# A change to a kernel

A Trainium2 kernel in Tile. Each change is traced through the code before it is run; then its result is given, and at the end why.

## The kernel

This version passes the check below.

~~~python
from contextlib import ExitStack
import concourse.bass as bass
import concourse.tile as tile
from concourse import mybir
from concourse.masks import make_identity
from concourse._compat import with_exitstack
F32 = mybir.dt.float32
F32R = mybir.dt.float32r
BF16 = mybir.dt.bfloat16
I32 = mybir.dt.int32
U16 = mybir.dt.uint16
AF = mybir.ActivationFunctionType
ALU = mybir.AluOpType
AX = mybir.AxisListType
P = 128
HEADS = 8
HD = 32
GROUP = 4
N_KINDS = 4
EPS = 1e-5
SLOPE = 0.2
NEG_INF = -9000000000000000.0
MASKED = -1e30
MIXED = (0, 1, 4, 5)
BY_BLOCKS = {7: (0, 1), 0: (4, 5)}
def by_blocks(t):
    return BY_BLOCKS.get(t, MIXED)
def place_of(h):
    return (h // 2 % 2) * P + (h // 4) * 2 * HD + (h % 2) * HD
FLOOR = 1e28
def by_chunk(place):
    return place.rearrange("p (c n) -> p c n", n=P)
@with_exitstack
def gnn_kernel(
    ctx: ExitStack,
    tc: tile.TileContext,
    x: bass.AP,
    adj: bass.AP,
    wq: bass.AP,
    bq: bass.AP,
    wk: bass.AP,
    bk: bass.AP,
    wv: bass.AP,
    bv: bass.AP,
    wo: bass.AP,
    bo: bass.AP,
    a_0: bass.AP,
    a_1: bass.AP,
    a_2: bass.AP,
    a_3: bass.AP,
    out: bass.AP,
):
    nc = tc.nc
    B, N, D = x.shape
    NT = N // P
    NC = D // P
    SCALE = HD ** (-0.5)
    HALF = 512
    NB = P // HD
    LAG = NT + 1
    LEAD = NT + 1
    KEY_STEPS = (6, 9, 10, 13, 16, 20, 22, 24)
    KEPT = LAG + 1
    const = ctx.enter_context(tc.tile_pool(name="const", bufs=1))
    graph = ctx.enter_context(tc.tile_pool(name="graph", bufs=2))
    keys = ctx.enter_context(tc.tile_pool(name="keys", bufs=1))
    work = ctx.enter_context(tc.tile_pool(name="work", bufs=2))
    ptp = ctx.enter_context(tc.tile_pool(name="ptp", bufs=7))
    dram = ctx.enter_context(tc.tile_pool(name="dram", bufs=2, space=bass.MemoryType.DRAM))
    small = ctx.enter_context(tc.tile_pool(name="small", bufs=4))
    ps_s = ctx.enter_context(tc.tile_pool(name="ps_s", bufs=1, space=bass.MemoryType.PSUM))
    ps_tr = ctx.enter_context(tc.tile_pool(name="ps_tr", bufs=2, space=bass.MemoryType.PSUM))
    ps_acc = ctx.enter_context(tc.tile_pool(name="ps_acc", bufs=2, space=bass.MemoryType.PSUM))
    banks = [ps_acc.tile([P, 2, D], F32, tag=f"acc{i}", name=f"acc{i}", bufs=1) for i in range(2)]
    sums_place, brief, early, late = (banks[i // 2][:, i % 2, :] for i in range(4))
    sides = [ps_s.tile([P, N], F32, tag=f"s{i}", name=f"s{i}") for i in range(2)]
    ident = const.tile([P, P], F32, name="ident")
    make_identity(nc, ident)
    less_half = const.tile([P, 1], F32, name="less_half")
    nc.vector.memset(less_half, -0.5)
    bq_t = const.tile([P, NC], F32, name="bq_t")
    bk_t = const.tile([P, NC], F32, name="bk_t")
    a_t = const.tile([P, NC, N_KINDS], F32, name="a_t")
    bv_t = const.tile([P, D], F32, name="bv_t")
    bo_t = const.tile([P, D], F32, name="bo_t")
    def load_biases():
        with nc.allow_non_contiguous_dma(reason="a few hundred elements, once"):
            nc.sync.dma_start(out=bq_t, in_=bq.rearrange("(c p) -> p c", p=P))
            nc.sync.dma_start(out=bk_t, in_=bk.rearrange("(c p) -> p c", p=P))
            for k, a in enumerate((a_0, a_1, a_2, a_3)):
                nc.sync.dma_start(out=a_t[:, :, k], in_=a.rearrange("(c p) o -> p (c o)", p=P))
        for i in range(2):
            nc.sync.dma_start(
                out=bv_t[:, i * P : (i + 1) * P].rearrange("p (r d) -> p r d", r=2),
                in_=bv.rearrange("(r i d) -> i r d", i=2, r=2)[i].partition_broadcast(P),
            )
        nc.sync.dma_start(out=bo_t, in_=bo.partition_broadcast(P))
    weight_rows = {}
    def load_weights():
        for w, name in ((wq, "wqT"), (wk, "wkT"), (wv, "wvT"), (wo, "woT")):
            weight_rows[name] = work.tile([P, NC, D], F32, tag="p", name=f"{name}_rows", bufs=4)
            nc.sync.dma_start(out=weight_rows[name], in_=w.rearrange("(c p) f -> p c f", p=P))
    def transposed_weight(name, copy=nc.vector.tensor_copy):
        rows = weight_rows[name]
        wt = const.tile([P, NC, D], F32, name=name)
        tr = ps_tr.tile([P, 4, P], F32, tag="tr", name=f"{name}_tr")
        for fc in range(NC):
            for oc in range(NC):
                nc.tensor.transpose(tr[:, fc * NC + oc, :], rows[:, oc, fc * P : (fc + 1) * P], ident)
        if name == "wvT":
            for fc in range(NC):
                nc.vector.tensor_copy(
                    wt[:, fc].rearrange("p (i r d) -> p r i d", i=2, r=2),
                    tr[:, fc * NC : (fc + 1) * NC].rearrange("p r (i d) -> p r i d", i=2),
                )
        else:
            copy(wt.rearrange("p c f -> p (c f)"), tr.rearrange("p c f -> p (c f)"))
        return wt
    def norm_of(mv):
        g = nc.gpsimd
        n = mv.shape[1]
        def place(name, dtype=F32):
            if n <= 4:
                return small.tile([P, 4], dtype, tag=name, name=name)[:, :n]
            places.append(name)
            return many[:, len(places) * n - n : len(places) * n].bitcast(dtype)
        places = []
        if n > 4:
            many = work.tile([P, D], F32, tag="wide", name="many", bufs=1)
        ve = place("ve")
        g.tensor_scalar(ve, mv[:, :, 1], EPS, None, ALU.add)
        r = place("r")
        g.tensor_tensor(r, ve, less_half.to_broadcast([P, n]), ALU.pow)
        shift = place("shift")
        g.tensor_tensor(shift, mv[:, :, 0], r, ALU.mult)
        g.tensor_scalar(shift, shift, -1.0, None, ALU.mult)
        return r, shift
    def stats_place(n):
        if n > 4:
            return work.tile([P, n, nc.vector.BN_AGGR_DIM], F32, tag="h0", name="mv", bufs=1)
        return small.tile([P, 4, nc.vector.BN_AGGR_DIM], F32, tag="mv", name="mv")[:, :n, :]
    def stats_of(xt, mv):
        st = small.tile([P, nc.vector.BN_STATS_DIM], F32, tag="bnst")
        nc.vector.bn_stats(out=st, in_=xt)
        nc.vector.bn_aggr(out=mv, in_=st)
    qds, kds, vs, keysets, weights = {}, {}, {}, {}, {}
    class Piece:
        def __init__(self, b, first, n=1):
            self.b, self.first, self.n = b, first, n
            self.cols = slice(first * P, (first + n) * P)
            self.projected, self.halved, self.queries = [], [], []
            self.tags = ("xin", "h0", "hT", "halves", "hTm") if n == 1 else ("pT", "pT", "pT", "p", "blocks")
        def buffer(self, i, shape, dtype=F32):
            tag = self.tags[i]
            if tag == "pT":
                return ptp.tile(shape, dtype, tag=tag, name=tag)
            bufs = {"p": 4, "blocks": 3, "halves": 2 if self.n == 1 else 4, "qt": 2, "xin": 2}.get(tag, 1)
            return work.tile(shape, dtype, tag=tag, name=tag, bufs=bufs)
        def load(self, queue=nc.gpsimd):
            self.x = self.buffer(0, [P, self.n, D])
            queue.dma_start(
                out=self.x, in_=x[self.b, self.cols, :].rearrange("(t p) d -> p t d", p=P)
            )
        def stats(self):
            mv = stats_place(self.n)
            for t in range(self.n):
                stats_of(self.x[:, t, :], mv[:, t, :])
            self.norm = norm_of(mv)
        def normed(self):
            r, shift = self.norm
            self.h = self.buffer(1, [P, self.n, D])
            for t in range(self.n):
                nc.scalar.activation(
                    self.h[:, t, :], self.x[:, t, :], AF.Relu,
                    bias=shift[:, t : t + 1], scale=r[:, t : t + 1],
                )
        def turn(self):
            self.hT = self.buffer(2, [P, NC, self.n * P])
            self.hTm = self.buffer(4, [P, NC, self.n * P])
            for c in range(NC):
                if self.n > 1:
                    tr = ps_tr.tile([P, self.n, P], F32, tag="tr", name="trn0")
                elif c == 0:
                    tr = by_chunk(late)
                for t in range(self.n):
                    nc.tensor.transpose(
                        tr[:, c if self.n == 1 else t, :], self.h[:, t, c * P : (c + 1) * P], ident
                    )
                if self.n > 1:
                    nc.scalar.copy(self.hT[:, c, :], tr.rearrange("p t n -> p (t n)"))
                    nc.vector.tensor_copy(
                        self.hTm[:, c, :].rearrange("p (t k b) -> p t k b", t=self.n, b=NB),
                        tr.rearrange("p t (b k) -> p t k b", b=NB),
                    )
            self.h_ps = tr
        def turned(self):
            nc.scalar.copy(self.hT, self.h_ps)
            nc.scalar.copy(
                self.hTm.rearrange("p c (k b) -> p c k b", b=NB),
                self.h_ps.rearrange("p c (b k) -> p c k b", b=NB),
            )
        def project(self, which, oc):
            wT, bias = ((weights["wkT"], bk_t), (weights["wqT"], bq_t))[which]
            b, w = self.b, self.n * P
            if b not in kds:
                kds[b] = dram.tile([NC, P, 2, N], F32, tag="kd", name=f"kd_{b}")
            if b not in qds and which == 1:
                qds[b] = dram.tile([NT, NC, P, 2, 2, P], F32, tag="qd", name=f"qd_{b}")
            if self.n > 1:
                ps = ps_tr.tile([P, w], F32, tag="tr", name="proj")
            else:
                ps = (brief, early)[which][:, oc * P : (oc + 1) * P]
            for fc in range(NC):
                nc.tensor.matmul(
                    ps,
                    lhsT=wT[:, fc, oc * P : (oc + 1) * P],
                    rhs=(self.hT, self.hTm)[which][:, fc, :],
                    start=(fc == 0),
                    stop=(fc == NC - 1),
                )
            self.projected.append((which, oc, ps, bias))
        def high(self):
            which, oc, ps, bias = self.projected.pop(0)
            halves = self.buffer(3, [P, 2 * self.n * P], F32R)
            order = "p (w t n) -> p w t n" if which == 0 else "p (t w n) -> p w t n"
            parts = halves.rearrange(order, w=2, n=P)
            ps = ps.rearrange("p (t n) -> p t n", n=P)
            nc.scalar.activation(parts[:, 0], ps, AF.Identity, bias=bias[:, oc : oc + 1])
            self.halved.append((which, oc, ps, bias, halves, parts))
        def split(self):
            which, oc, ps, bias, halves, parts = self.halved.pop(0)
            nc.vector.scalar_tensor_tensor(
                parts[:, 1], ps, bias[:, oc : oc + 1], parts[:, 0].bitcast(F32), ALU.add, ALU.subtract
            )
            halves = halves.bitcast(F32)
            if which == 0:
                self.write_keys(oc, halves, nc.sync)
            elif self.n > 1:
                to = qds[self.b][self.first : self.first + self.n, oc]
                for twice in range(2):
                    (nc.sync, nc.scalar)[twice].dma_start(
                        out=to[:, :, twice].rearrange("t p w n -> p t (w n)"),
                        in_=halves.rearrange("p (t x) -> p t x", t=self.n),
                    )
            else:
                self.queries.append((oc, halves))
        def raised(self, which):
            self.full = work.tile([P, NC, P], F32, tag="wide", name="full", bufs=1)
            for _ in range(NC):
                _, oc, ps, bias = self.projected.pop(0)
                nc.scalar.activation(self.full[:, oc], ps, AF.Identity, bias=bias[:, oc : oc + 1])
        def halve(self, which):
            halves = self.buffer(3, [P, NC, 2, P], F32R)
            nc.gpsimd.tensor_copy(halves[:, :, 0], self.full)
            nc.gpsimd.tensor_tensor(halves[:, :, 1], self.full, halves[:, :, 0].bitcast(F32), ALU.subtract)
            places = [(oc, halves[:, oc].bitcast(F32).rearrange("p w n -> p (w n)")) for oc in range(NC)]
            if which == 0:
                for oc, place in places:
                    self.write_keys(oc, place, nc.gpsimd)
            else:
                self.queries = places
        def write_queries(self):
            for oc, halves in self.queries:
                nc.gpsimd.dma_start(
                    out=qds[self.b][self.first, oc].rearrange("p u w n -> p u (w n)"),
                    in_=halves.unsqueeze(1).to_broadcast([P, 2, 2 * P]),
                )
        def write_keys(self, oc, halves, queue):
            queue.dma_start(
                out=kds[self.b][oc, :, :, self.cols],
                in_=halves.rearrange("p (w n) -> p w n", w=2),
            )
        def values(self):
            b = self.b
            if b not in vs:
                vs[b] = graph.tile([P, NT, D], F32, tag="v", name=f"v_{b}")
            for t in range(self.n):
                ps = late if self.n == 1 else ps_tr.tile([P, D], F32, tag="tr", name="vproj")
                self.vproj = ps
                for i, hT in enumerate((self.hTm, self.hT)):
                    for fc in range(NC):
                        nc.tensor.matmul(
                            ps[:, i * P : (i + 1) * P],
                            lhsT=hT[:, fc, t * P : (t + 1) * P],
                            rhs=weights["wvT"][:, fc, i * P : (i + 1) * P],
                            start=(fc == 0),
                            stop=(fc == NC - 1),
                        )
                if self.n > 1:
                    self.biased(t)
        def biased(self, t=0):
            nc.vector.tensor_tensor(vs[self.b][:, self.first + t, :], self.vproj, bv_t, ALU.add)
    def load_key(b, h):
        kt = keys.tile([P, N], F32R, tag=f"k{h}", name=f"k{h}_{b}")
        c, r = divmod(h, GROUP)
        nc.sync.dma_start(
            out=kt.bitcast(F32),
            in_=kds[b][c, r * HD : (r + 1) * HD]
            .rearrange("d w n -> (d w) n").unsqueeze(1).to_broadcast([2 * HD, 2, N]),
        )
        keysets.setdefault(b, {})[h] = kt
    def mixed(rows):
        return rows.rearrange("(b k) n -> k b n", b=NB)
    def in_order(rows):
        return rows.rearrange("(k b) n -> b k n", b=NB)
    def blocks_of(p):
        blocks = work.tile([P, NB, NT, HD], F32, tag="blocks", bufs=3)
        nc.vector.transpose(blocks.rearrange("p b j q -> p j b q"), p)
        return blocks.rearrange("p b j q -> p b (j q)")
    def placed(blocks, pT):
        for a in range(NB):
            nc.sync.dma_start(
                out=pT[:, a * NT * HD : (a + 1) * NT * HD], in_=blocks[a * HD : (a + 1) * HD]
            )
        return pT.rearrange("p (a j q) -> p j a q", a=NB, j=NT)
    h1s, x1ds, masks = {}, {}, {}
    h1T = const.tile([P, NC, N], F32, name="h1T")
    mirror = const.tile([P, NT // 2, NT // 2, P], F32, name="mirror")
    def mirrored(t, first, end):
        half = NT // 2
        if t >= half:
            return [mirror[:, first - t - 1 : end - t - 1, t - half, :]]
        places = []
        for j in range(first, min(end, half)):
            row, at = (half - 1, t) if j == half - 1 else (half - 2, t + j - 1)
            places.append(mirror[:, row, at : at + 1, :])
        if end > half:
            places.append(mirror[:, t, max(first, half) - half : end - half, :])
        return places
    def mirrored_block(t, j):
        return mirrored(t, j, j + 1)[0][:, 0, :]
    kinds_seen = const.tile([P, B * NT], F32, name="kinds_seen")
    class Attend:
        def __init__(self, b, t):
            self.b, self.t = b, t
            self.rows = slice(t * P, (t + 1) * P)
            self.probs, self.turned = {}, {}
            self.second = (1, 3, 5, 7) if b * NT + t < LAG else (4, 6)
        def load_queries(self):
            self.qt = work.tile([P, HEADS, P], F32R, tag="qt")
            q = qds[self.b][self.t].rearrange("c (r d) u w n -> (d u w) (c r) n", d=HD)
            nc.sync.dma_start(out=self.qt.bitcast(F32), in_=q)
        def load(self):
            self.adj = work.tile([P, N], I32, tag="adj", bufs=1)
            (nc.gpsimd if self.b + self.t else nc.sync).dma_start(
                out=self.adj, in_=mixed(adj[self.b, self.rows, :])
            )
        def load_nodes(self):
            self.xb = work.tile([P, D], F32, tag="xb", bufs=1)
            nc.gpsimd.dma_start(out=self.xb, in_=mixed(x[self.b, self.rows, :]))
        def mask(self):
            nc.gpsimd.tensor_scalar(self.neg, self.adj, 0.0, MASKED, ALU.is_equal, ALU.mult)
            self.sums = small.tile([P, HEADS], F32, tag="sums")
        def add_bias(self):
            nc.gpsimd.tensor_tensor(self.xb, self.xb, bo_t, ALU.add)
        def flag(self):
            i = self.b * NT + self.t
            self.neg = work.tile([P, N], BF16, tag="neg", bufs=KEPT)
            masks[self.b, self.t] = self.neg
            nc.scalar.activation(
                self.neg, self.adj, AF.Square, bias=less_half, accum_out=kinds_seen[:, i : i + 1]
            )
        def scores(self, h):
            self.ps = sides[h in self.second]
            for nh in range(N // HALF):
                cols = slice(nh * HALF, (nh + 1) * HALF)
                nc.tensor.matmul(
                    self.ps[:, cols],
                    lhsT=self.qt[:, h, :],
                    rhs=keysets[self.b][h][:, cols],
                    start=True,
                    stop=True,
                )
        def softmax_max(self, h):
            p = work.tile([P, N], F32, tag="p", bufs=4)
            nmx = small.tile([P, 1], F32, tag="nmx")
            nc.vector.tensor_tensor_reduce(
                out=p, in0=sides[h in self.second], in1=self.neg, scale=-SCALE, scalar=FLOOR,
                op0=ALU.add, op1=ALU.min, accum_out=nmx,
            )
            self.probs[h] = (p, nmx)
        def softmax_exp(self, h):
            p, nmx = self.probs[h]
            to, of = p, p
            if (h in MIXED) != (h in by_blocks(self.t)):
                was = p
                p = work.tile([P, N], F32, tag="p", bufs=4)
                orders = "p (j q b) -> p j b q", "p (j b q) -> p j b q"
                if h not in MIXED:
                    orders = "p (j b q) -> p j q b", "p (j q b) -> p j q b"
                to, of = (a.rearrange(order, b=NB, q=HD) for a, order in zip((p, was), orders))
                self.probs[h] = p, nmx
            nc.scalar.activation(to, of, AF.Exp, bias=nmx, scale=-1.0, accum_out=self.sums[:, h : h + 1])
        def turn(self, h, half):
            if half == 0:
                self.turned[h] = ptp.tile([P, NT, P], F32, tag="pT", name="pT")
            copy = nc.vector.tensor_copy if h in MIXED else nc.scalar.copy
            turn_half(self.probs[h][0], self.turned[h], half, copy)
        def turn_blocks(self, h):
            self.blocks = blocks_of(self.probs[h][0])
        def place_blocks(self, h):
            self.turned[h] = placed(self.blocks, ptp.tile([P, N], F32, tag="pT", name="pT"))
        def reciprocals(self):
            rec = small.tile([P, HEADS], F32, tag="rec")
            nc.vector.tensor_scalar(rec, self.sums, 1e-30, None, ALU.max)
            nc.vector.reciprocal(rec, rec)
            self.wide = work.tile([P, HEADS, HD], F32, tag="wide", bufs=1)
            nc.gpsimd.tensor_copy(self.wide, rec.unsqueeze(2).to_broadcast([P, HEADS, HD]))
        def turn_reciprocals(self):
            self.rec_ps = by_chunk(brief)
            for g in range(NC):
                heads = self.wide[:, g * GROUP : (g + 1) * GROUP, :]
                nc.tensor.transpose(self.rec_ps[:, g, :], heads.rearrange("p g d -> p (g d)"), ident)
        def turned_reciprocals(self):
            self.recT = work.tile([P, NC, P], F32, tag="x1b", bufs=1)
            nc.scalar.copy(self.recT, self.rec_ps)
        def combine(self, g):
            for j in range(NT):
                for r in range(GROUP):
                    h = g * GROUP + r
                    nc.tensor.matmul(
                        sums_place[r * HD : (r + 1) * HD, g * P : (g + 1) * P],
                        lhsT=vs[self.b][:, j, place_of(h) : place_of(h) + HD],
                        rhs=self.turned[h][:, j],
                        start=(j == 0),
                        stop=(j == NT - 1),
                    )
        def combined(self):
            self.oT = work.tile([P, NC, P], F32, tag="h0", bufs=1)
            nc.vector.tensor_tensor(self.oT, by_chunk(sums_place), self.recT, ALU.mult)
        def output(self):
            self.y = brief
            for g in range(NC):
                nc.tensor.matmul(
                    self.y, lhsT=self.oT[:, g, :], rhs=weights["woT"][:, g, :], start=(g == 0), stop=(g == NC - 1)
                )
        def residual(self):
            self.x1 = work.tile([P, D], F32, tag="x1", bufs=1)
            nc.vector.tensor_tensor(self.x1, self.y, self.xb, ALU.add)
        def keep(self):
            if self.t == 0:
                x1ds[self.b] = dram.tile([N, D], F32, tag=f"x1d{self.b}", name=f"x1d_{self.b}", bufs=1)
            nc.sync.dma_start(out=x1ds[self.b][self.rows, :], in_=self.x1)
        def normed(self):
            if self.t == 0:
                h1s[self.b] = graph.tile([P, NT, D], F32, tag="h1", name=f"h1_{self.b}")
            r, shift = self.norm
            nc.scalar.activation(
                h1s[self.b][:, self.t, :], self.x1, AF.Relu, bias=shift[:, 0:1], scale=r[:, 0:1]
            )
        def turn_normed(self):
            tr = by_chunk(brief)
            for c in range(NC):
                nc.tensor.transpose(tr[:, c, :], h1s[self.b][:, self.t, c * P : (c + 1) * P], ident)
            self.h1_ps = tr
        def turned_normed(self):
            nc.scalar.copy(
                h1T[:, :, self.rows].rearrange("p c (b k) -> p c b k", b=NB),
                self.h1_ps.rearrange("p c (k b) -> p c b k", b=NB),
            )
    def norms(tile_0, piece):
        both = [(a, x) for a, x in ((tile_0, tile_0 and tile_0.x1), (piece, piece and piece.x[:, 0, :])) if a]
        if both:
            mv = stats_place(len(both))
            for i, (_, xt) in enumerate(both):
                stats_of(xt, mv[:, i, :])
            r, shift = norm_of(mv)
            for i, (a, _) in enumerate(both):
                a.norm = r[:, i : i + 1], shift[:, i : i + 1]
    def turn_half(p, pT, half, copy=nc.scalar.copy):
        tr = ps_tr.tile([P, 4, P], F32, tag="tr", name="trp")
        for j in range(4):
            jj = half * 4 + j
            nc.tensor.transpose(tr[:, j, :], p[:, jj * P : (jj + 1) * P], ident)
        copy(pT[:, half * 4 : half * 4 + 4, :], tr)
    class Edges:
        def __init__(self, b, t, last=False):
            self.b, self.t, self.last = b, t, last
            self.rows = slice(t * P, (t + 1) * P)
            self.side = sides[t % 2 if last else 1]
            self.tags = {"sel": ("p", 4), "pT1": ("pT", 7)} if last else {}
            if last and t % 2:
                self.tags |= {"ha": ("hT", 1), "x1b": ("x1", 1), "h0": ("xb", 1)}
            self.sums = (late if t % 2 else sums_place) if last else early
        def buffer(self, tag, shape):
            tag, bufs = self.tags.get(tag, (tag, 1))
            return (ptp if tag in ("pT", "pT1") else work).tile(shape, F32, tag=tag, name=tag, bufs=bufs)
        def prepare(self):
            self.ha = self.buffer("ha", [P, NC, P])
            for c in range(NC):
                nc.gpsimd.tensor_scalar(
                    self.ha[:, c].rearrange("p (k b) -> p k b", b=NB),
                    h1T[:, c, self.rows].rearrange("p (b k) -> p k b", b=NB),
                    a_t[:, c, 0:1], 0.0, ALU.mult, ALU.add,
                )
        def score(self, nh):
            first, end = nh * NT // 2, (nh + 1) * NT // 2
            for j in range(first, min(end, self.t)):
                block = self.side[:, j * P : (j + 1) * P]
                nc.tensor.transpose(
                    block.rearrange("p (b k) -> p k b", b=NB), mirrored_block(j, self.t), ident
                )
            cols = slice(max(first, self.t) * P, end * P)
            if self.t < end:
                for c in range(NC):
                    nc.tensor.matmul(
                        self.side[:, cols],
                        lhsT=self.ha[:, c, :],
                        rhs=h1T[:, c, cols],
                        start=(c == 0),
                        stop=(c == NC - 1),
                    )
        def keep(self, nh):
            first, end = max(nh * NT // 2, self.t + 1), (nh + 1) * NT // 2
            for place in mirrored(self.t, first, end) if first < end else ():
                width = place.shape[1]
                blocks = self.side[:, first * P : (first + width) * P]
                nc.scalar.copy(
                    place.rearrange("p j (k b) -> p j k b", b=NB),
                    blocks.rearrange("p (j b k) -> p j k b", b=NB, k=HD),
                )
                first += width
        def softmax_max(self):
            self.sel = self.buffer("sel", [P, N])
            self.top = small.tile([P, 1], F32, tag="top")
            nc.vector.tensor_tensor_reduce(
                out=self.sel, in0=self.side, in1=masks[self.b, self.t], scale=-SLOPE, scalar=3e38,
                op0=ALU.add, op1=ALU.min, accum_out=self.top,
            )
        def bend(self):
            if not self.last:
                self.less = work.tile([P, N], F32, tag="less", name="less", bufs=1)
                nc.scalar.activation(self.less, self.sel, AF.Relu, scale=1 - 1 / SLOPE)
        def leak(self):
            self.nmx = small.tile([P, 1], F32, tag="nmx1")
            if self.last:
                for to, y in ((self.nmx, self.top), (self.sel, self.sel)):
                    nc.vector.scalar_tensor_tensor(to, y, 1 / SLOPE, y, ALU.mult, ALU.min)
            else:
                less = small.tile([P, 1], F32, tag="less1")
                nc.gpsimd.tensor_scalar(less, self.top, 0.0, 1 / SLOPE - 1, ALU.min, ALU.mult)
                nc.gpsimd.tensor_tensor(self.nmx, self.top, less, ALU.add)
                nc.gpsimd.tensor_tensor(self.sel, self.sel, self.less, ALU.subtract)
        def softmax_exp(self):
            self.total = small.tile([P, 1], F32, tag="total")
            nc.scalar.activation(
                self.sel, self.sel, AF.Exp, bias=self.nmx, scale=-1.0, accum_out=self.total
            )
        def load_nodes(self):
            self.x1 = self.buffer("x1b", [P, D])
            nc.gpsimd.dma_start(out=self.x1, in_=x1ds[self.b][self.rows, :])
        def turn_blocks(self):
            self.blocks = blocks_of(self.sel)
        def place_blocks(self):
            self.pT = placed(self.blocks, self.buffer("pT1", [P, N]))
        def gather(self, half):
            for j in range(half * NT // 2, (half + 1) * NT // 2):
                for a in range(NB):
                    nc.tensor.matmul(
                        self.sums[a * HD : (a + 1) * HD, :], lhsT=self.pT[:, j, a], rhs=h1s[self.b][:, j, :],
                        start=(j == 0), stop=(j == NT - 1),
                    )
        def store(self):
            rec = small.tile([P, 1], F32, tag="rec1")
            nc.vector.reciprocal(rec, self.total)
            ot = self.buffer("h0", [P, D])
            nc.vector.scalar_tensor_tensor(ot, self.sums, rec, self.x1, ALU.mult, ALU.add)
            nc.sync.dma_start(out=mixed(out[self.b, self.rows, :]), in_=ot)
    def layer_1_of_kinds(b):
        h1 = graph.tile([P, NT, D], F32, tag="h1", name=f"h1g_{b}")
        for t in range(NT):
            rows = slice(t * P, (t + 1) * P)
            xt = work.tile([P, D], F32, tag="x1", bufs=1)
            nc.sync.dma_start(out=xt, in_=in_order(x1ds[b][rows, :]))
            mv = stats_place(1)
            stats_of(xt, mv[:, 0, :])
            r, shift = norm_of(mv)
            nc.scalar.activation(h1[:, t, :], xt, AF.Relu, bias=shift[:, 0:1], scale=r[:, 0:1])
            tr = by_chunk((early, brief)[t % 2])
            for c in range(NC):
                nc.tensor.transpose(tr[:, c, :], h1[:, t, c * P : (c + 1) * P], ident)
            nc.scalar.copy(h1T[:, :, rows], tr)
        for t in range(NT):
            rows = slice(t * P, (t + 1) * P)
            at = work.tile([P, N], I32, tag="adj", bufs=1)
            nc.sync.dma_start(out=at, in_=adj[b, rows, :])
            xt = work.tile([P, D], F32, tag="x1b", bufs=1)
            nc.sync.dma_start(out=xt, in_=in_order(x1ds[b][rows, :]))
            code = work.tile([P, N], BF16, tag="neg", bufs=KEPT)
            nc.gpsimd.tensor_scalar(code, at, 5.0, 0.0, ALU.min, ALU.max)
            sel = work.tile([P, N], F32, tag="sel", bufs=1)
            nc.vector.memset(sel, NEG_INF)
            for k in range(N_KINDS):
                ha = work.tile([P, NC, P], F32, tag="ha", bufs=1)
                for c in range(NC):
                    nc.gpsimd.tensor_scalar(
                        ha[:, c], h1T[:, c, rows], a_t[:, c, k : k + 1], 0.0, ALU.mult, ALU.add
                    )
                is_k = work.tile([P, N], U16, tag="neg", bufs=KEPT)
                nc.vector.tensor_scalar(is_k, code, float(k + 1), None, ALU.is_equal)
                e = sides[k % 2]
                for nh in range(N // HALF):
                    cols = slice(nh * HALF, (nh + 1) * HALF)
                    for c in range(NC):
                        nc.tensor.matmul(
                            e[:, cols], lhsT=ha[:, c, :], rhs=h1T[:, c, cols],
                            start=(c == 0), stop=(c == NC - 1),
                        )
                nc.vector.copy_predicated(sel, is_k, e)
            nc.vector.scalar_tensor_tensor(sel, sel, SLOPE, sel, ALU.mult, ALU.max)
            nmx = small.tile([P, 1], F32, tag="nmx1")
            nc.vector.tensor_reduce(nmx, sel, AX.X, ALU.max, negate=True)
            total = small.tile([P, 1], F32, tag="total")
            nc.scalar.activation(sel, sel, AF.Exp, bias=nmx, scale=1.0, accum_out=total)
            pT = ptp.tile([P, NT, P], F32, tag="pT1", name="pT1g", bufs=1)
            for half in range(2):
                turn_half(sel, pT, half)
            o = late
            for j in range(NT):
                nc.tensor.matmul(o, lhsT=pT[:, j, :], rhs=h1[:, j, :], start=(j == 0), stop=(j == NT - 1))
            rec = small.tile([P, 1], F32, tag="rec1")
            nc.vector.reciprocal(rec, total)
            ot = work.tile([P, D], F32, tag="h0", bufs=1)
            nc.vector.scalar_tensor_tensor(ot, o, rec, xt, ALU.mult, ALU.add)
            nc.sync.dma_start(out=out[b, rows, :], in_=ot)
    def attend_of(s):
        return Attend(*divmod(s, NT)) if 0 <= s < B * NT else None
    def edges_of(s):
        s -= LAG
        return Edges(*divmod(s, NT), s >= (B - 1) * NT) if 0 <= s < B * NT else None
    def piece_of(s):
        s += LEAD
        return Piece(*divmod(s, NT)) if s < B * NT else None
    with tc.manual_schedule():
        first = [Piece(0, 0, 4), Piece(0, 4, 4)]
        piece_was, piece_next = Piece(1, 0), piece_of(0)
        now, nxt = attend_of(0), attend_of(1)
        for piece in first:
            piece.load(nc.sync)
        load_weights()
        piece_was.load(nc.sync)
        now.load()
        load_biases()
        piece_next.load(nc.sync)
        for piece in first:
            piece.stats()
        for name in ("wqT", "wkT"):
            weights[name] = transposed_weight(name, nc.scalar.copy)
        def projected(piece, which):
            for oc in range(NC):
                piece.project(which, oc)
                piece.high()
                piece.split()
        first[0].normed()
        first[0].turn()
        first[1].normed()
        projected(first[0], 1)
        for name in ("wvT", "woT"):
            weights[name] = transposed_weight(name)
        first[1].turn()
        projected(first[0], 0)
        now.load_queries()
        projected(first[1], 0)
        for h in range(4):
            load_key(0, h)
        projected(first[1], 1)
        for h in range(4, HEADS):
            load_key(0, h)
        piece_was.stats()
        piece_was.normed()
        now.flag()
        now.mask()
        nxt.load()
        first[0].values()
        piece, edge, edge_was = piece_next, None, None
        piece.stats()
        piece_was.turn()
        piece_was.turned()
        for oc in range(NC):
            piece_was.project(0, oc)
        piece_was.raised(0)
        gone = was = None
        for s in range(B * NT + 1):
            b, t = divmod(s, NT)
            def load_keys(h, end):
                if t == NT - 1 and b + 1 < B and 2 * h + end in KEY_STEPS:
                    load_key(b + 1, KEY_STEPS.index(2 * h + end))
                if t == 0 and 0 < b < B and 2 * (HEADS + h) + end in KEY_STEPS:
                    load_key(b, KEY_STEPS.index(2 * (HEADS + h) + end))
            nxt2, edge_nxt, piece_nxt = attend_of(s + 2), edges_of(s + 1), piece_of(s + 1)
            for h in range(HEADS):
                ending, eh = (now, h - 1) if h >= 1 else (was, HEADS - 1)
                turning, th = (now, h - 2) if h >= 2 else (was, HEADS + h - 2)
                load_keys(h, 0)
                if now:
                    now.scores(h)
                if h == 0 and piece_was:
                    piece_was.halve(0)
                if s == 0 and h == 1:
                    first[1].values()
                if h == 3 and edge:
                    edge.softmax_max()
                if now:
                    now.softmax_max(h)
                if h == 5:
                    if was:
                        was.residual()
                    norms(was, piece_nxt)
                if h == 1 and edge:
                    edge.keep(0)
                if h == 2 and gone:
                    gone.turned_normed()
                if ending:
                    ending.softmax_exp(eh)
                if h == 3 and was:
                    was.turned_reciprocals()
                if h == 3 and edge:
                    edge.bend()
                    edge.keep(1)
                if h == 3:
                    if was:
                        was.combine(1)
                    if piece_was:
                        piece_was.biased()
                    if was:
                        was.combined()
                if h == 5 and piece:
                    piece.turn()
                    piece.turned()
                if turning and th in by_blocks(turning.t):
                    turning.turn_blocks(th)
                    turning.place_blocks(th)
                elif turning:
                    turning.turn(th, 0)
                    turning.turn(th, 1)
                if h == 0:
                    if edge:
                        edge.score(0)
                    if gone:
                        gone.normed()
                    if edge_was:
                        edge_was.turn_blocks()
                        edge_was.place_blocks()
                if h == 1:
                    if gone:
                        gone.turn_normed()
                    if piece_was:
                        piece_was.project(1, 0)
                        piece_was.project(1, 1)
                    if was:
                        was.reciprocals()
                    if piece_nxt:
                        piece_nxt.load()
                if h == 2:
                    if edge:
                        edge.score(1)
                    if piece_was:
                        piece_was.values()
                    if was:
                        was.turn_reciprocals()
                        was.add_bias()
                if h == 3:
                    if nxt:
                        nxt.load_queries()
                    if edge:
                        edge.leak()
                    if edge_was:
                        edge_was.load_nodes()
                    if nxt:
                        nxt.flag()
                        nxt.mask()
                if h == 4:
                    if was:
                        was.output()
                    if piece_was:
                        piece_was.raised(1)
                        piece_was.halve(1)
                    if piece:
                        piece.normed()
                    if piece_was:
                        piece_was.write_queries()
                    if edge_nxt:
                        edge_nxt.prepare()
                    if nxt2:
                        nxt2.load()
                if h == 6:
                    if edge:
                        edge.softmax_exp()
                    if was:
                        was.keep()
                    if now:
                        now.load_nodes()
                if h == 7:
                    if piece:
                        piece.project(0, 0)
                        piece.project(0, 1)
                    if edge_was:
                        edge_was.gather(0)
                        edge_was.gather(1)
                        edge_was.store()
                    if piece:
                        piece.raised(0)
                    if now:
                        now.combine(0)
                load_keys(h, 1)
            gone, was, now, nxt = was, now, nxt, nxt2
            edge_was, edge = edge, edge_nxt
            piece_was, piece = piece, piece_nxt
        gone.normed()
        gone.turn_normed()
        gone.turned_normed()
        tiles = [edge_was, edge] + [edges_of(B * NT + LAG - NT + t) for t in range(1, NT)]
        for i in range(1, len(tiles) + 2):
            edge = tiles[i] if i < len(tiles) else None
            if edge:
                edge.score(0)
                edge.score(1)
            if i <= len(tiles):
                tiles[i - 1].turn_blocks()
                tiles[i - 1].place_blocks()
            if i >= 3:
                tiles[i - 3].store()
            if i >= 2:
                tiles[i - 2].load_nodes()
            if edge:
                edge.keep(0)
                edge.keep(1)
                edge.softmax_max()
                edge.bend()
                edge.leak()
                edge.softmax_exp()
            if i + 1 < len(tiles):
                tiles[i + 1].prepare()
            if i >= 2:
                tiles[i - 2].gather(0)
                tiles[i - 2].gather(1)
        tiles[-1].store()
        seen = small.tile([P, B], F32, tag="seen", bufs=1)
        nc.vector.tensor_reduce(seen, kinds_seen.rearrange("p (b t) -> p b t", t=NT), AX.X, ALU.max)
        turned = ps_tr.tile([B, P], F32, tag="tr", name="seenT")
        nc.tensor.transpose(turned, seen, ident)
        most = small.tile([B, 1], F32, tag="most", bufs=1)
        nc.vector.tensor_reduce(most, turned, AX.X, ALU.max)
        row = ps_tr.tile([1, B], F32, tag="tr", name="row")
        nc.tensor.transpose(row, most, ident[:B, :B])
        top = small.tile([1, B + 1], F32, tag="tops", bufs=1)
        nc.vector.tensor_copy(top[:, :B], row)
        nc.vector.tensor_reduce(top[:, B : B + 1], top[:, :B], AX.X, ALU.max)
        other = small.tile([1, B + 1], I32, tag="other", bufs=1)
        nc.vector.tensor_scalar(other, top, N / 4 + 1.0, None, ALU.is_gt)
    def found(i):
        return nc.values_load(
            other[0:1, i : i + 1], min_val=0, max_val=1,
            skip_runtime_bounds_check_because="the result of a comparison is 0 or 1",
        )
    with tc.If(found(B) > 0):
        for b in range(B):
            with tc.If(found(b) > 0):
                layer_1_of_kinds(b)
_INS = [
    "x", "adj",
    "L0_gnn_Wq", "L0_gnn_bq", "L0_gnn_Wk", "L0_gnn_bk", "L0_gnn_Wv", "L0_gnn_bv", "L0_gnn_Wo", "L0_gnn_bo",
    "L1_gnn_a_0", "L1_gnn_a_1", "L1_gnn_a_2", "L1_gnn_a_3",
]
def kernel(**inputs):
    import numpy as np
    import concourse.bacc as bacc
    from concourse.bass_utils import run_bass_kernel_spmd
    nc = bacc.Bacc("TRN2", target_bir_lowering=False, num_devices=1)
    arrays, args = {}, []
    for name in _INS:
        a = np.ascontiguousarray(inputs[name])
        arrays[f"in_{name}"] = a
        args.append(nc.dram_tensor(f"in_{name}", a.shape, mybir.dt.from_np(a.dtype), kind="ExternalInput").ap())
    shape = inputs["x"].shape
    args.append(nc.dram_tensor("out_0", shape, F32, kind="ExternalOutput").ap())
    with tile.TileContext(nc) as tc:
        gnn_kernel(tc, *args)
    r = run_bass_kernel_spmd(nc, [arrays], core_ids=[0])
    return r.results[0]["out_0"]
~~~

## The check

Each version is built for the chip and then run in the instruction-level simulator with its race detector on. The run must end, and the outputs must be finite and agree with the reference within bounds. A version can fail by a data race, a semaphore race, a deadlock, NaN or inf, wrong values, a read of memory that it has not written, or a refusal by the build. The simulator fills memory that was never written with NaN and refuses most reads of bytes that still belong to an earlier tile. Tile gives a tile its slot at its first write; tiles of one tag take their slots in the order in which the code first writes them, while other ready work may be reordered; a deadlock over slots is found when the kernel is built. The race detector takes semaphore waits and drains, with what follows from them, as order. Queue order serves between TensorE's matmuls and transposes, except in the row-tile case below; on another engine it does not order a compute instruction's write after an earlier compute instruction's read, whatever the distance. It also counts as data races, when nothing orders them, two engines on one PSUM bank and 32-partition quadrant, reads included; two matmuls from different row tiles of one tiling mode into one bank and quadrant; and two Pool instructions in which different Q7 cores both read or both write the same 16 partitions, the cores being counted from each operand's start partition. A wait on an engine's compute instruction covers its earlier compute instructions. Most reads of SBUF or PSUM bytes last written under another tensor's name are refused, padding included.

## Change 1, to the kernel above

~~~diff
--- before.py
+++ after.py
@@ -426,7 +426,7 @@
                         stop=(j == NT - 1),
                     )
         def combined(self):
-            self.oT = work.tile([P, NC, P], F32, tag="h0", bufs=1)
+            self.oT = self.recT
             nc.vector.tensor_tensor(self.oT, by_chunk(sums_place), self.recT, ALU.mult)
         def output(self):
             self.y = brief
@@ -700,12 +700,12 @@
                     first[1].values()
                 if h == 3 and edge:
                     edge.softmax_max()
-                if now:
-                    now.softmax_max(h)
-                if h == 5:
+                if h == 6:
                     if was:
                         was.residual()
                     norms(was, piece_nxt)
+                if now:
+                    now.softmax_max(h)
                 if h == 1 and edge:
                     edge.keep(0)
                 if h == 2 and gone:
@@ -714,16 +714,13 @@
                     ending.softmax_exp(eh)
                 if h == 3 and was:
                     was.turned_reciprocals()
+                if h == 3 and piece_was:
+                    piece_was.raised(1)
                 if h == 3 and edge:
                     edge.bend()
                     edge.keep(1)
-                if h == 3:
-                    if was:
-                        was.combine(1)
-                    if piece_was:
-                        piece_was.biased()
-                    if was:
-                        was.combined()
+                if h == 3 and piece_was:
+                    piece_was.biased()
                 if h == 5 and piece:
                     piece.turn()
                     piece.turned()
@@ -764,17 +761,17 @@
                         nxt.load_queries()
                     if edge:
                         edge.leak()
-                    if edge_was:
-                        edge_was.load_nodes()
+                    if piece_was:
+                        piece_was.halve(1)
                     if nxt:
                         nxt.flag()
                         nxt.mask()
                 if h == 4:
                     if was:
-                        was.output()
-                    if piece_was:
-                        piece_was.raised(1)
-                        piece_was.halve(1)
+                        was.combine(1)
+                        was.combined()
+                    if edge_was:
+                        edge_was.gather(0)
                     if piece:
                         piece.normed()
                     if piece_was:
@@ -783,7 +780,16 @@
                         edge_nxt.prepare()
                     if nxt2:
                         nxt2.load()
+                if h == 5:
+                    if was:
+                        was.output()
+                    if edge_was:
+                        edge_was.load_nodes()
                 if h == 6:
+                    if piece:
+                        piece.project(0, 0)
+                        piece.project(0, 1)
+                        piece.raised(0)
                     if edge:
                         edge.softmax_exp()
                     if was:
@@ -791,15 +797,9 @@
                     if now:
                         now.load_nodes()
                 if h == 7:
-                    if piece:
-                        piece.project(0, 0)
-                        piece.project(0, 1)
                     if edge_was:
-                        edge_was.gather(0)
                         edge_was.gather(1)
                         edge_was.store()
-                    if piece:
-                        piece.raised(0)
                     if now:
                         now.combine(0)
                 load_keys(h, 1)
~~~

### Trace

1. Hunks in order.
- `combined`: `self.oT = self.recT`. The product goes in place into tag `x1b` (one slot), and tag `h0` loses a user.
- Top of the h body: `residual` and `norms` move from h=5 to h=6, ahead of `softmax_max(6)`. They touch `brief`, `xb`, `x1`, `xin` and small tiles.
- h=3, first part: `raised(1)` arrives (reads `early`, writes `wide`). `combine(1)` and `combined` leave; `biased` stays.
- h=3, second part: `edge_was.load_nodes` leaves and `halve(1)` arrives.
- h=4: `output`, `raised(1)` and `halve(1)` leave. `combine(1)`, `combined` and `edge_was.gather(0)` arrive.
- h=5, new: `output`, then `load_nodes` (tag `x1b`).
- h=6: `project(0,0)`, `project(0,1)` and `raised(0)` arrive (`brief`, `wide`).
- h=7: `gather(1)`, `store` and `combine(0)` stay.

2. PSUM geometry. `banks` holds two tiles `[P, 2, D]` F32 with D=256, since `D // P` is NC and `bv` is split in two halves of P. Each tile is 2·256·4 = 2048 bytes, one whole bank. Bank 0 holds `sums_place` and `brief`; bank 1 holds `early` and `late`.

3. `oT` in place. Does the DVE write alias badly? `tensor_tensor(self.oT, by_chunk(sums_place), self.recT, ALU.mult)` has equal shapes, one PSUM input, and output equal to in1 element by element at the same addresses. Each element is read before its own product is written, and `tensor_tensor` has no two-port mode. `output` reads it at h=5 through a Tile dependency. That use is sound.

4. Slot `x1b`, one buffer. First writes per trip are `turned_reciprocals` at h=3 and then `load_nodes` at h=5. Between them come `combined` (h=4) and `output` (h=5, on the line before `load_nodes`). The loaded nodes are last read by `store` at h=7, and the next `recT` comes at h=3 of the next trip. No release follows in code the write that needs it, so no slot cycle arises.

5. Tag `pT`, 7 slots. Does the later `combine(1)` overfill it? On a middle trip, `was` heads 4..7 stay live until h=4, which is 4 slots. `now` turns head 0 at h=2, head 1 at h=3 and head 2 at h=4, the last before the h=4 block. That is 4+3 = 7, exactly `bufs=7`. Head 3 at h=5 follows `combine(1)`. Heads 0..5 before `combine(0)` at h=7 make 6. Non-last edges use the separate `pT1`. On the first trip there is no `was`, and the last loop trip has no `now`. It fits.

6. `brief` over a trip: `turn_normed` h=1, its read `turned_normed` h=2, `turn_reciprocals` h=2, its read h=3, `output` h=5, `residual` at the top of h=6, `project(0,·)` lower in h=6, `raised(0)` h=6. Each read stands before the next overwrite. `combine(1)` and `output` are complete accumulation groups with no other group opened inside them. Closed.

7. `x1`, `xb`, `wide`, `halves`. `residual` at h=6 writes `x1`, whose earlier content was last read by `gone.normed` at h=0. `xb` is read there before `now.load_nodes` later in h=6. `wide` goes `raised(0)` h=6, `halve(0)` h=0, `reciprocals` h=1, `turn_reciprocals` h=2, `raised(1)` h=3, `halve(1)` h=3, strictly alternating. `halves` from `halve(1)` is read by `write_queries` at h=4 and has two slots. `norms` at h=6 still precedes `gone.normed` and `piece.normed` of the next trip. All close.

8. `early`. `project(1,·)` writes it at h=1, `raised(1)` now reads it at h=3, and `gather(0)` overwrites it at h=4. The move of `raised(1)` makes that legal. `store` reads it at h=7, before the next h=1.

9. Is `gather` still one unbroken group? `gather(0)` issues j=0..3 with `start=(j == 0)` in each of four quadrants at h=4. `gather(1)` issues j=4..7 with no start at h=7. So the group on bank 1 stays open across h=5 and h=6. Before, both halves were adjacent at h=7.

10. What TensorE work in bank 1 falls between them? At h=5 `if h == 5 and piece: piece.turn()` runs. With n=1, `tr = by_chunk(late)`, and two fp32 transposes write all 128 partitions of `late`. `late` is reused by `values` (a start group) and by transposes on every trip, so these transposes can be right only if they overwrite, as a start does. The Trainium skill (PSUM) states that a starting matmul clears the written-bits of the whole 2 KiB bank on the quadrants it writes, not only its own columns.
All bits of `early` are thus cleared while its data stays. `gather(1)` at j=4 finds clear bits and overwrites the sum of j=0..3; j=5..7 then add. The stored aggregate has only blocks 4..7, while `total` still covers all 1024 columns. On a chip no error is raised, and the values are finite.

11. Does a trip exist with both `piece` and `edge_was`? `piece` at trip s is `piece_of(s)`, valid for s+9 < 8B (NT=8). `edge_was` at trip s is `edges_of(s-1)`, valid from s=10. Both exist when 10 ≤ s < 8B−9.
- B=2: pieces end at s=6, edges start later, no overlap.
- B=3: 8B−9 = 15, so s=10..14 overlap.
- B=4: s=10..22 overlap.
`B = x.shape[0]`, and the shape of x is not printed. B is at least 2, from `Piece(1, 0)`.

12. What do the printed lines suggest about B? `Edges` borrows `late` and the piece tag `hT` only when `last`, that is for graph B−1, when no pieces remain. For earlier graphs it keeps separate `ha` and uses only `early`, as if pieces still ran beside it. With B=2 the pieces would be over before any edge, and that separation would serve nothing. The rotating two-slot `v` over many graphs points the same way. This is evidence for B≥3, not proof.

13. With B=2, are other start matmuls in bank 1 between h=4 and h=7? `project(1,·)` is at h=1 and `values` at h=2; both belong to pieces. `project(0,·)` and `output` are in bank 0. So with B=2 nothing would break the gather. The tail loop calls both halves adjacently and is unchanged.

14. Weighing. Slots, buffers and read order close. The one fault is the gather group split around `piece.turn()` in the same bank, first met at s=10 if B≥3. On a chip it gives finite wrong sums, about half the neighbours lost for the affected rows, with no race, since bank accesses by TensorE stay in order. The forecast is wrong values, with the unprinted B as the remaining doubt.

Verdict before the run: it gives wrong values (chance of passing: 25 in 100).

### Result

The version deadlocked.

~~~text
DeadlockException: Deadlock detected!
Tile v_2_2655 (needed by I-2676, InstTensorTensor from kernel.py::292) is waiting for a slot of tag 'v' of pool 'graph' (bufs=2); all of that tag's slots are held by v_0_342, v_1_460.
Tile trp_2708 (needed by I-2709, InstMatmult from kernel.py::474) is waiting for a slot of tag 'tr' of pool 'ps_tr' (bufs=2); all of that tag's slots are held by trp_2678, trp_2684.
If the tiles on a line above must be live at the same time, raise bufs= for their tag or give some of them another tag.
  line 877, in kernel: with tile.TileContext(nc) as tc:
~~~

## Trying a fix

Line one: I-2676 is the add in `biased`, the first write of `v_2`, while `v_0` and `v_1` hold both `v` slots. `piece_of(s)` is tile s+9, so graph 2's first piece is `piece_was` at s=8. There `was` is tile 7 of graph 0, and its `combine(1)` is the last reader of `v_0`. The change moved that to h=4 but left `biased` at h=3. The `trp` line likely follows: head 1's two halves wait for VectorE copies queued behind the add. The repair puts `biased` after `combine(1)`; h=4 keeps the later combine and still precedes `piece.turn` on `late`. Graph 2 also proves B≥3, so the split gather of steps 9 to 11 needs mending: `gather(0)` goes to h=5, after that turn.

~~~diff
--- before.py
+++ after.py
@@ -720,6 +720,4 @@
                     edge.bend()
                     edge.keep(1)
-                if h == 3 and piece_was:
-                    piece_was.biased()
                 if h == 5 and piece:
                     piece.turn()
@@ -771,6 +769,6 @@
                         was.combine(1)
                         was.combined()
-                    if edge_was:
-                        edge_was.gather(0)
+                    if piece_was:
+                        piece_was.biased()
                     if piece:
                         piece.normed()
@@ -785,4 +783,5 @@
                         was.output()
                     if edge_was:
+                        edge_was.gather(0)
                         edge_was.load_nodes()
                 if h == 6:
~~~

`v_0` is released before `v_2` is written. `late` is read at h=4 and overwritten only at h=5. From the h=5 block to `gather(1)` at h=7, TensorE writes in bank 1 only the gather; `output` and `project` use bank 0, so the written-bits of `early` survive. `pT` still peaks at 7 of 7, and `x1b` alternates as before. The remaining risk is another slot order hidden behind the deadlock; the recount shows none. Chance of passing: 88 in 100.

The patched version passed the check.

The pass confirms that no slot cycle is left and that the outputs agree; the patched version was not run on a chip. No run tested the `gather(0)` hunk alone, so the second fault is not proven by a run. The patch cures the deadlock. It gives up the start of `gather` at h=4, and it moves `biased` on each trip though the slot asks for that only at t=0.

## Why change 1 failed

The first write of a tile that takes a slot of a full tag must not hold back, on its own engine or through others, the last reader of the tile that gives the slot up. Here the second line of the message closes the circle. `combine(1)` stands on TensorE behind head 2's transposes of h=4. Those wait for a `tr` slot, and both slots are held by head 1's halves, whose VectorE copies stand behind the add in `biased`. In the kernel given, `was.combine(1)` stood just before `piece_was.biased()` in h=3, and that order protected the slot.

The second rule is the one that step 10 takes from the skill page on PSUM: no start may fall in the bank and quadrants of an open group whose sum is still to be added to. Both gather halves once stood together at h=7, which kept it.

On a chip. The build stops while the instructions are being ordered, so no program exists and nothing reaches a chip.

The trace in hindsight. No step visited tag `v`. Step 1 wrote "`biased` stays" and did not ask what now follows it; step 12 named the two-slot `v` only as evidence about B. Step 14's "Slots, buffers and read order close" was therefore false for `v`, and so was its "The one fault"; the verdict forecast wrong values where the build stopped on a deadlock.

The printed code showed it: `vs[b] = graph.tile(...)` in a pool with `bufs=2`, `lhsT=vs[self.b]` in `combine`, and piece index s+8 for `piece_was`. At s=8 three graphs meet, two trips before the trace's s=10. Step 5 counted `pT` slots but not the `tr` ones.

With B≥3 settled, the doubt of steps 11 to 14 is gone, and steps 9 to 11 likely describe a real second fault. No run met it: the first build stopped earlier, and the patched version had both faults mended at once.

To carry over. When a reader is moved later past a write, or a write earlier past a reader, on the same engine or another, check whether that write is the first write of a tile in a full tag whose slot the reader releases. Trace the trip where the tile index rolls over into the next graph, and follow what each engine holds back meanwhile.
